# A change to a kernel

A Trainium2 kernel in raw Bass. Each change is traced through the code before it is run; then its result is given, and at the end why.

## The inputs

From the reference program:

~~~python
kernel_name = 'mk_flamingo_gated_d1_seqx_r4_356c52'
~~~

The reference program's inputs, by name, type and shape:

~~~text
x: float32 [32, 128, 512]
ctx_2048: float32 [32, 128, 512]
g_xattn: float32 [1]
g_ffn: float32 [1]
L0_xattn_q_w: float32 [512, 512]
L0_xattn_q_b: float32 [512]
L0_xattn_k_w: float32 [512, 512]
L0_xattn_k_b: float32 [512]
L0_xattn_v_w: float32 [512, 512]
L0_xattn_v_b: float32 [512]
L0_xattn_k_img_w: float32 [512, 512]
L0_xattn_k_img_b: float32 [512]
L0_xattn_v_img_w: float32 [512, 512]
L0_xattn_v_img_b: float32 [512]
L0_xattn_o_w: float32 [512, 512]
L0_xattn_o_b: float32 [512]
L0_xattn_norm_q_w: float32 [512]
L0_xattn_norm_k_w: float32 [512]
L0_xattn_norm_k_img_w: float32 [512]
L0_ffn_W_fc: float32 [2048, 512]
L0_ffn_W_proj: float32 [512, 2048]
~~~

## The kernel

This version passes the check below. Parts that the changes do not touch are left out, as marked.

~~~python
from contextlib import ExitStack
import concourse.bass as bass
from concourse import mybir
F32 = mybir.dt.float32
F16 = mybir.dt.float16
BF16 = mybir.dt.bfloat16
ALU = mybir.AluOpType
ACT = mybir.ActivationFunctionType
AX = mybir.AxisListType
RMAX = bass.bass_isa.ReduceOp.max
P = 128
LN_EPS = 1e-5
QK_EPS = 1e-6
FFN_EPS = 2.0 ** -23
TINY = 1e-30
GROUP = 64
TERNARY_CLIP = 1.001171767711639404296875e-08
X_SCALE = 2.0 ** 10
W_MAX = 2.0 ** 10
C_MAX = 2.0 ** 14
QK_SCALE = 2.0 ** 10
V_SCALE = 2.0 ** -18
LOG_P_SCALE = 9.70406052783923
R_MAX = 181.0
def gated_cross_attention_kernel(nc, x, ctx_t, gains, wq_t, wk_t, wv_t, wo_t, q_b, k_b, o_b, norm_q, norm_k, v_b,
                                 w_fc_t, w_proj_t, out):
    NT = x.shape[0]
    D = x.shape[2]
    C = D // P
    HID = w_fc_t.shape[2]
    M = HID // P
    HD = 32
    H = D // HD
    J = 4
    NG = NT // J
    R = 2 * P
    UP = 4
    LAG = 4
    NU = HID * D // (P * 512)
    TERN = 8
    TD = 5
    TABS = 6
    TAHEAD = 4
    assert C == 4 and M == 4 * UP and H == 16 and NT % J == 0 and J * TERN == 2 * NU
    stack = ExitStack()
    with stack:
        def sb(name, shape, dt=F32):
            return stack.enter_context(nc.sbuf_tensor(name, shape, dt))
        def sem(name):
            return stack.enter_context(nc.semaphore(name))
        def sems(name, n):
            return [sem(f"{name}{i}") for i in range(n)]
        banks = [stack.enter_context(nc.psum_tensor(f"bank{i}", [P, 512], F32)) for i in range(8)]
# ... lines 54 to 154 left out
        big = sb("big", [P, 4 * C * 512])
        stage = [big[:, s * 2048:(s + 1) * 2048] for s in range(4)]
        ht_hi, ht_lo = ([big[:, o + 4096 * i:o + 4096 * i + 2048].bitcast(F16) for i in range(2)] for o in (0, 2048))
        before_out = [out_sb[i // 2][:, i % 2 * 256:(i % 2 + 1) * 256].bitcast(BF16) for i in range(4)]
        abs_w = [sb(f"abs_w{i}", [P, 512], BF16)[:, :] for i in range(TABS - 2)] + before_out[0:2]
        t_scale = [sb(f"t_scale{i}", [P, 512], BF16)[:, :] for i in range(TD - 1)] + before_out[2:3]
        t_mask = [sb(f"t_mask{i}", [P, 512], BF16)[:, :] for i in range(TD - 1)] + before_out[3:4]
        vb_wide = x1[0][:, :].rearrange("p (c k) -> p c k", c=C)
        ob_in = x1[1]
        nk_in = x1[2]
        consts_ready = sem("consts_ready")
        zeros_ready = sem("zeros_ready")
        small_in = sem("small_in")
        stage_in = sems("stage_in", 4)
        w_top_part, w_top_spread, w_top_ready, w_scale_ready, w_hi_ready = (
            sem(n) for n in ("w_top_part", "w_top_spread", "w_top_ready", "w_scale_ready", "w_hi_ready"))
        w_lo_ready = sems("w_lo_ready", 4)
        w_step_ready = sem("w_step_ready")
        gain_ready, vb_ready, wov_done, setup_dve = (sem(n) for n in ("gain_ready", "vb_ready", "wov_done", "setup_dve"))
        abs_ready, sign_ready, gsum_done, tscale_ready, tmax_ready, tmask_ready, tsigned_ready, tern_ready = (
            sem(n) for n in ("abs_ready", "sign_ready", "gsum_done", "tscale_ready", "tmax_ready", "tmask_ready",
                             "tsigned_ready", "tern_ready"))
        fc_top_part, fc_top_spread, fc_top_ready, ffn_consts = (
            sem(n) for n in ("fc_top_part", "fc_top_spread", "fc_top_ready", "ffn_consts"))
        x_in = sems("x_in", 4)
        ctx_in = sems("ctx_in", 2)
        out_free = sems("out_free", 2)
        dve_step = sem("dve_step")
        ln1_ready, ln1_rstd_ready, xn_ready, xt_done, xhi_ready, xlo_ready = (
            sem(n) for n in ("ln1_ready", "ln1_rstd_ready", "xn_ready", "xt_done", "xhi_ready", "xlo_ready"))
        ctx_part_ready, ctx_spread, ctx_top_ready, ctx_step_ready, ctx_scale_ready, chi_ready, clo_ready = (
            sem(n) for n in ("ctx_part_ready", "ctx_spread", "ctx_top_ready", "ctx_step_ready", "ctx_scale_ready",
                             "chi_ready", "clo_ready"))
        q_done, k_done, v_done, o_done = (sem(n) for n in ("q_done", "k_done", "v_done", "o_done"))
        qraw_ready, kraw_ready, qss_ready, kss_ready = (
            sem(n) for n in ("qraw_ready", "kraw_ready", "qss_ready", "kss_ready"))
        qms_ready, qrms_ready, qn_ready, kms_ready, krms_ready, kn_ready = (
            sem(n) for n in ("qms_ready", "qrms_ready", "qn_ready", "kms_ready", "krms_ready", "kn_ready"))
        qt_done, kt_done, qhi_ready, qlo_ready, khi_ready, klo_ready, vhi_ready, vlo_ready = (
            sem(n) for n in ("qt_done", "kt_done", "qhi_ready", "qlo_ready", "khi_ready", "klo_ready", "vhi_ready",
                             "vlo_ready"))
        s_done = sem("s_done")
        top_ready, bias_ready, exp_ready, pt_done, phi_ready, plo_ready, pv_done = (
            sem(n) for n in ("top_ready", "bias_ready", "exp_ready", "pt_done", "phi_ready", "plo_ready", "pv_done"))
        pinv_ready, attn_ready, at_done, ahi_ready, alo_ready = (
            sem(n) for n in ("pinv_ready", "attn_ready", "at_done", "ahi_ready", "alo_ready"))
        xb_ready, x1_ready, ln2_ready, ln2_rstd_ready, x1n_ready, ft_done, fhi_ready, flo_ready = (
            sem(n) for n in ("xb_ready", "x1_ready", "ln2_ready", "ln2_rstd_ready", "x1n_ready", "ft_done", "fhi_ready",
                             "flo_ready"))
        up_done, relu_ready, hhi_ready, h_ready, hlo_ready, hh_ready, hsum_ready = (
            sem(n) for n in ("up_done", "relu_ready", "hhi_ready", "h_ready", "hlo_ready", "hh_ready", "hsum_ready"))
        hms_ready, hrms_ready, hgain_ready = (sem(n) for n in ("hms_ready", "hrms_ready", "hgain_ready"))
        hss_done = sem("hss_done")
        down_done, out_ready = (sem(n) for n in ("down_done", "out_ready"))
        block = stack.enter_context(nc.Block())
        def need(eng, s, n):
            if not isinstance(n, int) or n > 0:
                eng.wait_ge(s, n)
        def held(eng, n):
            if not isinstance(n, int):
                eng.compute_val(n)
            return n
        def piece(t, f):
            return UP * t - 2 * UP + f
        def pairs_before(g, j):
            return 2 * g + j // 2 - 1
        def last_slot(t):
            return isinstance(t, int) and t == NT - 1
        def units(t, place, tern):
            if not tern:
                return ()
            if t < 2:
                here = (place,) if t or place > 1 else () if place == 0 else (0, 1)
            else:
                here = (2 * place, 2 * place + 1) if place < 4 else ()
            return [TERN * t + n for n in here]
        def ternary_place(n):
            if n < NU:
                return w1[:, n // 4, (n % 4) * 512:(n % 4 + 1) * 512]
            return w2[:, n - NU, :]
        def ternary_stage(b):
            return (b, 2) if b < 4 else (2 + b % 2, 3 + (b - 4) // 2)
        @block.sync
        def _(sp):
            def load_tile(t, b):
                need(sp, xb_ready, t - 3)
                sp.dma_start(x_sb[b][:, :], x[bass.ds(t, 1), :, :]).then_inc(x_in[b], 16)
                need(sp, clo_ready, t - 1)
                sp.dma_start(ctx_sb[b % 2][:, :], ctx_t[bass.ds(t, 1), :, :]).then_inc(ctx_in[b % 2], 16)
            def load_ternary(b):
                if b < 4:
                    sp.wait_ge(w_lo_ready[b], 1)
                    if b == 3:
                        sp.wait_ge(wov_done, 1)
                else:
                    sp.wait_ge(sign_ready, 4 * (b - 2) + 4)
                s = ternary_stage(b)[0]
                src = w_fc_t[:, b, :] if b < 4 else w_proj_t[:, (b - 4) * 4:(b - 3) * 4, :]
                sp.dma_start(stage[s], src).then_inc(stage_in[s], 16)
            def store(t, i):
                sp.wait_ge(out_ready, t + 1)
                sp.dma_start(out[bass.ds(t, 1), :, :], out_sb[i % 2][:, :]).then_inc(out_free[i % 2], 16)
            sp.dma_start(x_sb[0][:, :], x[0:1, :, :]).then_inc(x_in[0], 16)
            sp.dma_start(ctx_sb[0][:, :], ctx_t[0:1, :, :]).then_inc(ctx_in[0], 16)
            for s, w in enumerate((wq_t, wk_t, wv_t, wo_t)):
                sp.dma_start(stage[s], w).then_inc(stage_in[s], 16)
                if s == 1:
                    for dst, src in ((gain_in, gains), (qb_sb, q_b), (kb_sb, k_b), (qk_norm, norm_q), (nk_in, norm_k),
                                     (ob_in, o_b), (vb_col, v_b)):
                        sp.dma_start(dst[:, :], src).then_inc(small_in, 16)
                    load_tile(1, 1)
            load_ternary(0)
            load_ternary(1)
            load_tile(2, 2)
            load_ternary(2)
            load_ternary(3)
            load_tile(3, 3)
            load_tile(4, 0)
            load_ternary(4)
            load_ternary(5)
            load_tile(5, 1)
            load_ternary(6)
            load_ternary(7)
            load_tile(6, 2)
            def round_of(g):
                for j in range(J):
                    t = J * g + j
                    if not isinstance(t, int) or t + 3 < NT:
                        load_tile(t + 3, (j + 3) % 4)
                    store(t - LAG, j)
            with sp.Fori(1, NG - 1) as g:
                round_of(g)
            round_of(NG - 1)
            for i in range(LAG):
                store(NT - LAG + i, i)
            for i in range(2):
                sp.wait_ge(out_free[i], 16 * (NT // 2 + 1))
        @block.tensor
        def _(pe):
            def transpose4(dst, src, done):
                for c in range(C):
                    last = nc.tensor.transpose(dst[:, c * P:(c + 1) * P], src[:, c * P:(c + 1) * P], ident[:, :])
                last.then_inc(done, 1)
            def project(dst, hi, lo, w, done):
                for c in range(C):
                    col = slice(c * P, (c + 1) * P)
                    nc.tensor.matmul(dst[:, :], hi[:, col], w_hi[w][:, c, :], start=(c == 0), stop=False)
                    nc.tensor.matmul(dst[:, :], hi[:, col], w_lo[w][:, c, :], start=False, stop=False)
                    last = nc.tensor.matmul(dst[:, :], lo[:, col], w_hi[w][:, c, :], start=False, stop=(c == C - 1))
                last.then_inc(done, 1)
            def spread(dst, column, done):
                nc.tensor.matmul(dst[:, 0:P], column.to_broadcast([P, P]), ident[:, :], start=True,
                                 stop=True).then_inc(done, 1)
            def ffn_up(g, j, f, dst, banks=1):
                t, i, n = J * g + j, (j // 2 + 1) % 2, UP * (j % 2) + f
                if n == 0:
                    pe.wait_ge(flo_ready, t)
                    need(pe, hms_ready, pairs_before(g, j))
                need(pe, relu_ready, piece(t, f) - banks + 1)
                for u in range(2):
                    m = 2 * n + u
                    half = slice(u * R, (u + 1) * R)
                    for c in range(C):
                        w = w1[:, c, m * P:(m + 1) * P]
                        nc.tensor.matmul(dst[:, half], w, ft_hi[i][:, c, :], start=(c == 0), stop=False)
                        last = nc.tensor.matmul(dst[:, half], w, ft_lo[i][:, c, :], start=False, stop=(c == C - 1))
                last.then_inc(up_done, 1)
            def ffn_down(g, j, p, dst, waits=1):
                i, sums = j // 2, j % 2 == 0 and p == (3 if waits == 4 else 1)
                if j % 2 == 0 and (p == 0 or waits == 4):
                    n = 2 * (3 - p) if waits == 4 else 0
                    pe.wait_ge(hlo_ready, piece(J * g + j, 0) - n)
                if sums:
                    pe.wait_ge(hsum_ready, (2 * UP - 1) * pairs_before(g, j))
                    pe.wait_ge(relu_ready, piece(J * g + j, 0))
                for m in range(4 * p, 4 * p + 4):
                    row = slice(m * R + j % 2 * P, m * R + j % 2 * P + P)
                    nc.tensor.matmul(dst[:, :], ht_hi[i][:, row], w2[:, m, :], start=(m == 0), stop=False)
                    last = nc.tensor.matmul(dst[:, :], ht_lo[i][:, row], w2[:, m, :], start=False, stop=(m == M - 1))
                    if p == 3 and m == M - 1:
                        last.then_inc(down_done, 1)
                    if sums:
                        square_sum(m % 4).then_inc(hss_done, 1)
            def square_sum(n):
                i, u = n // 2, n % 2
                return nc.tensor.matmul(up_ps[:, i:i + 1], hh_sum[:, u * R + i * P:u * R + (i + 1) * P], ones_col[:, :],
                                        start=(u == 0), stop=(u == 1))
            def ternary(n):
                pe.wait_ge(abs_ready, n + 1)
                need(pe, tscale_ready, n)
                need(pe, relu_ready, piece(n // TERN, 0))
                nc.tensor.matmul(up_ps[:, :], group_ones[:, :], abs_w[n % TABS], start=True, stop=True).then_inc(gsum_done, 1)
            def normed_rows(t, dst):
                pe.wait_ge(x1n_ready, t + 1)
                transpose4(dst, x1n, ft_done)
            def values_of(t, b):
                pe.wait_ge(plo_ready, 4 * t + b + 1)
                for u in range(4):
                    h = slice((4 * u + b) * HD, (4 * u + b + 1) * HD)
                    q = slice(u * P, (u + 1) * P)
                    nc.tensor.matmul(mix_ps[:, h], pt_hi[b % 2][:, q], v_hi[:, h], start=True, stop=False)
                    nc.tensor.matmul(mix_ps[:, h], pt_hi[b % 2][:, q], v_lo[:, h], start=False, stop=False)
                    last = nc.tensor.matmul(mix_ps[:, h], pt_lo[b % 2][:, q], v_hi[:, h], start=False, stop=True)
                last.then_inc(pv_done, 1)
            def probs_t(t, b):
                pe.wait_ge(exp_ready, 4 * t + b + 1)
                transpose4((tr_a, tr_b)[b % 2], p_sb[b], pt_done)
            def project_out(t):
                if isinstance(t, int) and t == 0:
                    pe.wait_ge(w_lo_ready[3], 1)
                pe.wait_ge(alo_ready, t + 1)
                project(o_ps, at_hi, at_lo, 3, o_done)
            def spread_weight(s, dst):
                pe.wait_ge(w_top_part, s + 1)
                if s == 0:
                    pe.wait_ge(ctx_top_ready, 1)
                else:
                    pe.wait_ge(w_top_ready, s)
                spread(dst, w_top[:, s:s + 1], w_top_spread)
            def constant_row():
                pe.wait_ge(vb_ready, 1)
                pe.wait_ge(stage_in[3], 16)
                for c in range(C):
                    last = nc.tensor.matmul(mix_ps[:, :], vb_wide[:, c, :], stage[3][:, c * D:(c + 1) * D], start=(c == 0),
                                            stop=(c == C - 1))
                last.then_inc(wov_done, 1)
            def slot(g, j, tern, up, down):
                t = J * g + j
                more, first = not last_slot(t), isinstance(t, int) and t == 0
                pe.wait_ge(qn_ready, t + 1)
                if first:
                    pe.wait_ge(xlo_ready, 1)
                else:
                    pe.wait_ge(alo_ready, t)
                transpose4(tr_a, qn, qt_done)
                if not first:
                    project_out(t - 1)
                pe.wait_ge(kn_ready, t + 1)
                if more:
                    pe.wait_ge(ctx_top_ready, t + 2)
                transpose4(tr_b, kn, kt_done)
                if down:
                    ffn_down(g, j, 0, mix_ps)
                if tern and t == 2:
                    pe.wait_ge(fc_top_part, 1)
                    spread(up_ps, fc_top[:, :], fc_top_spread)
                    pe.wait_ge(fc_top_ready, 1)
                for n in units(t, 0, tern):
                    ternary(n)
                if more:
                    pe.wait_ge(xn_ready, t + 2)
                    pe.wait_ge(qlo_ready, t + 1)
                    transpose4(tr_a, xn, xt_done)
                pe.wait_ge(qlo_ready, t + 1)
                pe.wait_ge(klo_ready, t + 1)
                pe.wait_ge(qraw_ready, t + 1)
                pe.wait_ge(kraw_ready, t + 1)
                pe.wait_ge(vlo_ready, t + 1)
                need(pe, x1_ready, t)
                for u in range(4):
                    col = slice(u * P, (u + 1) * P)
                    for n, (q, k) in enumerate(((qt_hi, kt_hi), (qt_hi, kt_lo), (qt_lo, kt_hi))):
                        for b in range(4):
                            row = slice(b * HD, (b + 1) * HD)
                            last = nc.tensor.matmul(score_ps[b][:, col], q[row, col], k[row, col], start=(n == 0),
                                                    stop=(n == 2))
                last.then_inc(s_done, 1)
                if first:
                    spread_weight(3, up_ps)
                    constant_row()
                    pe.wait_ge(w_top_ready, 4)
                if not first:
                    normed_rows(t - 1, tr_b)
                for p in range(1, 4):
                    if down:
                        ffn_down(g, j, p, mix_ps)
                    for n in units(t, p, tern):
                        ternary(n)
                if more:
                    pe.wait_ge(xlo_ready, t + 2)
                probs_t(t, 0)
                for n in units(t, 4, tern):
                    ternary(n)
                if up:
                    if tern:
                        pe.wait_ge(tscale_ready, TERN * t + TERN)
                        pe.wait_ge(tern_ready, NU)
                    ffn_up(g, j, 0, up_ps)
                need(pe, flo_ready, t)
                probs_t(t, 1)
                if more:
                    project(q_ps, xt_hi, xt_lo, 0, q_done)
                if down:
                    pe.wait_ge(out_ready, t - LAG + 1)
                elif first:
                    pe.wait_ge(setup_dve, 1)
                else:
                    pe.wait_ge(attn_ready, t)
                values_of(t, 0)
                probs_t(t, 2)
                values_of(t, 1)
                for n in units(t, 5, tern):
                    ternary(n)
                if up:
                    ffn_up(g, j, 1, up_ps)
                probs_t(t, 3)
                values_of(t, 2)
                if more:
                    pe.wait_ge(clo_ready, t + 2)
                    project(k_ps, ct_hi, ct_lo, 1, k_done)
                values_of(t, 3)
                for n in units(t, 6, tern):
                    ternary(n)
                if up:
                    ffn_up(g, j, 2, up_ps)
                if not (isinstance(t, int) and t + 2 >= NT):
                    pe.wait_ge(ctx_part_ready, t + 3)
                    spread(tr_b, ctx_part[:, :], ctx_spread)
                pe.wait_ge(attn_ready, t + 1)
                transpose4(tr_a, attn, at_done)
                if more:
                    project(v_ps, ct_hi, ct_lo, 2, v_done)
                for n in units(t, 7, tern):
                    ternary(n)
                if up:
                    ffn_up(g, j, 3, up_ps)
            pe.wait_ge(consts_ready, 5)
            pe.wait_ge(ctx_part_ready, 1)
            spread(tr_b, ctx_part[:, :], ctx_spread)
            pe.wait_ge(xn_ready, 1)
            transpose4(tr_a, xn, xt_done)
            spread_weight(0, tr_b)
            spread_weight(1, tr_b)
            pe.wait_ge(w_lo_ready[0], 1)
            pe.wait_ge(xlo_ready, 1)
            project(q_ps, xt_hi, xt_lo, 0, q_done)
            spread_weight(2, tr_b)
            pe.wait_ge(w_lo_ready[1], 1)
            pe.wait_ge(clo_ready, 1)
            project(k_ps, ct_hi, ct_lo, 1, k_done)
            pe.wait_ge(w_top_ready, 3)
            pe.wait_ge(ctx_part_ready, 2)
            spread(tr_b, ctx_part[:, :], ctx_spread)
            pe.wait_ge(w_lo_ready[2], 1)
            project(v_ps, ct_hi, ct_lo, 2, v_done)
            for j in range(J):
                slot(0, j, True, j >= 2, False)
            pe.wait_ge(tern_ready, 2 * NU)
            with pe.Fori(1, NG - 1) as g:
                for j in range(J):
                    slot(g, j, False, True, True)
            for j in range(J):
                slot(NG - 1, j, False, True, True)
            project_out(NT - 1)
            for p in range(4):
                ffn_down(NG, 0, p, mix_ps)
            pe.wait_ge(klo_ready, NT)
            normed_rows(NT - 1, tr_b)
            for p in range(4):
                ffn_down(NG, 1, p, tr_a)
            for j in range(2):
                for f in range(UP):
                    ffn_up(NG, j, f, score_ps[f], 4)
            pe.wait_ge(out_ready, NT - 3)
            for p in range(4):
                ffn_down(NG, 2, p, mix_ps, 4)
            pe.wait_ge(out_ready, NT - 2)
            for p in range(4):
                ffn_down(NG, 3, p, tr_a)
        @block.scalar
        def _(act):
            def copy_hi(dst, src, done, scale=1.0):
                nc.scalar.activation(dst, src, ACT.Copy, scale=scale).then_inc(done, 1)
            def x_hi(t):
                act.wait_ge(xt_done, t + 1)
                need(act, q_done, t)
                copy_hi(xt_hi[:, :], tr_a[:, :], xhi_ready)
            def context_hi(t, par):
                act.wait_ge(ctx_scale_ready, t + 1)
                need(act, v_done, t)
                nc.scalar.activation(ct_hi[:, :], ctx_sb[par][:, :], ACT.Identity,
                                     scale=ctx_scale[:, :]).then_inc(chi_ready, 1)
            def square_sum(t, raw, raw_ready, n, total, done):
                act.wait_ge(raw_ready, t + 1)
                need(act, done, t)
                nc.scalar.activation(square_out[n][:, :], raw[:, :], ACT.Square,
                                     accum_out=total[:, :]).then_inc(done, 1)
            def v_hi_of(t):
                act.wait_ge(v_done, t + 1)
                need(act, pv_done, 4 * t)
                copy_hi(v_hi[:, :], v_ps[:, :], vhi_ready, V_SCALE)
            def relu_hi(g, j, f, src):
                t = J * g + j
                k = piece(t, f)
                n = UP * (j % 2) + f
                act.wait_ge(up_done, k + 1)
                need(act, h_ready, k - 1)
                need(act, hhi_ready, k - 1)
                nc.scalar.activation(relu_sb[f % 2][:, :], src[:, :], ACT.Relu, scale=relu_scale[:, :]).then_inc(relu_ready, 1)
                act.wait_ge(relu_ready, k + 1)
                nc.scalar.activation(ht_hi[(j // 2 + 1) % 2][:, n * 512:(n + 1) * 512], relu_sb[f % 2][:, :],
                                     ACT.Square).then_inc(hhi_ready, 1)
            def squares(g, j, f):
                k, n = piece(J * g + j, f), UP * (j % 2) + f
                act.wait_ge(h_ready, k + 1)
                if n == 0:
                    need(act, hss_done, 4 * pairs_before(g, j))
                    dst = hh_sum
                else:
                    need(act, hsum_ready, (2 * UP - 1) * pairs_before(g, j) + max(0, n - 2))
                    dst = hh_sb[f % 2]
                nc.scalar.activation(dst[:, :], h_sb[f % 2][:, :], ACT.Square).then_inc(hh_ready, 1)
            def ternary(n):
                if n >= 2 * NU:
                    return
                s, loads = ternary_stage(n // 4)
                if n % 4 == 0:
                    act.wait_ge(stage_in[s], 16 * loads)
                src = stage[s][:, (n % 4) * 512:(n % 4 + 1) * 512]
                need(act, gsum_done, n - TABS + 1)
                need(act, tmask_ready, n - TABS + 1)
                nc.scalar.activation(abs_w[n % TABS], src, ACT.Abs, scale=2.0).then_inc(abs_ready, 1)
                nc.scalar.activation(ternary_place(n), src, ACT.Sign).then_inc(sign_ready, 1)
            def normed_hi(t, j):
                act.wait_ge(ft_done, t + 1)
                nc.scalar.activation(ft_hi[j // 2][:, :, j % 2 * P:(j % 2 + 1) * P],
                                     tr_b[:, :].rearrange("p (c t) -> p c t", c=C), ACT.Copy).then_inc(fhi_ready, 1)
# ... lines 582 to 592 left out
            def probs_hi(t, b):
                act.wait_ge(pt_done, 4 * t + b + 1)
                need(act, pv_done, 4 * t + b - 1)
                copy_hi(pt_hi[b % 2][:, :], (tr_a, tr_b)[b % 2][:, :], phi_ready)
            def weight_hi(s):
                act.wait_ge(w_scale_ready, s + 1)
                nc.scalar.activation(w_hi[s][:, :, :].rearrange("p c n -> p (c n)"), stage[s], ACT.Identity,
                                     scale=w_scale[:, s:s + 1]).then_inc(w_hi_ready, 1)
            def slot(g, j, tern, up, down):
# ... lines 602 to 611 left out
                if more and not first:
                    context_hi(t + 1, (j + 1) % 2)
                for n in units(t, 0, tern):
                    ternary(n + TAHEAD)
                if more:
                    x_hi(t + 1)
                if first:
                    context_hi(1, 1)
                exps(t, 0)
                for n in units(t, 1, tern):
                    ternary(n + TAHEAD)
                exps(t, 1)
                if first:
                    weight_hi(3)
                if not first:
                    normed_hi(t - 1, (j - 1) % J)
                for n in units(t, 2, tern):
                    ternary(n + TAHEAD)
                exps(t, 2)
                probs_hi(t, 0)
                exps(t, 3)
                for n in units(t, 3, tern):
                    ternary(n + TAHEAD)
                probs_hi(t, 1)
                if up:
# ... lines 637 to 639 left out
                    squares(g, j, 0)
                for n in units(t, 4, tern):
                    ternary(n + TAHEAD)
                probs_hi(t, 2)
                if more:
# ... lines 645 to 648 left out
                if up:
                    squares(g, j, 1)
                for n in units(t, 5, tern):
                    ternary(n + TAHEAD)
                if more:
                    square_sum(t + 1, k_raw, kraw_ready, 1, k_ss, kss_ready)
                if up:
                    relu_hi(g, j, 2, up_ps)
                for n in units(t, 6, tern):
                    ternary(n + TAHEAD)
                act.wait_ge(at_done, t + 1)
                need(act, o_done, t)
# ... lines 661 to 665 left out
                if up:
                    relu_hi(g, j, 3, up_ps)
                for n in units(t, 7, tern):
                    ternary(n + TAHEAD)
            for s in range(3):
                weight_hi(s)
# ... lines 672 to 679 left out
            for n in range(TAHEAD):
                ternary(n)
            v_hi_of(0)
            for j in range(J):
# ... lines 684 to 698 left out
        def _(dve):
            def sub_lo(dst, src, hi, hi_ready, n, done):
                dve.wait_ge(hi_ready, n)
                nc.vector.tensor_tensor(dst, src, hi, ALU.subtract).then_inc(done, 1)
            def row_stats(src, raw, mv, pair, done, n):
                first = held(dve, 4 * n + 1)
                nc.vector.bn_stats(raw[:, :], src).then_inc(done, 1)
                dve.wait_ge(consts_ready, 5)
                dve.wait_ge(done, first)
                nc.vector.bn_aggr(mv[:, :], raw[:, :]).then_inc(done, 1)
                dve.wait_ge(done, 4 * n + 2)
                nc.vector.tensor_scalar(pair[:, 0:1], mv[:, 0:1], -1.0, None, ALU.mult).then_inc(done, 1)
                nc.vector.tensor_scalar(pair[:, 1:2], mv[:, 1:2], LN_EPS, X_SCALE ** -2, ALU.add,
                                        ALU.mult).then_inc(done, 1)
            def x_stats(t, b, times):
                dve.wait_ge(x_in[b], 16 * times)
                need(dve, xn_ready, t)
                row_stats(x_sb[b][:, :], ln1_raw, ln1_mv, ln1_in, ln1_ready, t)
            def context_max(t, par, times):
                dve.wait_ge(ctx_in[par], 16 * times)
                need(dve, ctx_spread, t)
                nc.vector.tensor_reduce(ctx_part[:, :], ctx_sb[par][:, :], AX.X, ALU.max,
                                        apply_absolute_value=True).then_inc(ctx_part_ready, 1)
            def context_top(t):
                dve.wait_ge(ctx_spread, t + 1)
                need(dve, ctx_step_ready, 3 * t)
                nc.vector.tensor_reduce(ctx_top[:, :], tr_b[:, 0:P], AX.X, ALU.max).then_inc(ctx_top_ready, 1)
            def output_scale(par, top):
                return nc.vector.tensor_scalar(o_unscale[par][:, :], top[:, :], TINY, o_unscale0[:, :], ALU.max, ALU.mult)
            def context_scale(t, par):
                dve.wait_ge(ctx_top_ready, t + 1)
                need(dve, chi_ready, t)
                need(dve, clo_ready, t)
                need(dve, kraw_ready, t)
                need(dve, x1_ready, t - 1)
                nc.vector.tensor_scalar(ctx_step[:, :], ctx_top[:, :], TINY, 1.0 / C_MAX, ALU.max,
                                        ALU.mult).then_inc(ctx_step_ready, 1)
                nc.vector.tensor_scalar(k_unscale[:, :], ctx_top[:, :], TINY, k_unscale0[:, :], ALU.max,
                                        ALU.mult).then_inc(ctx_step_ready, 1)
                if isinstance(t, int) and t == 0:
                    nc.vector.tensor_copy(ctx_top0[:, :], ctx_top[:, :]).then_inc(ctx_step_ready, 1)
                else:
                    output_scale(par, ctx_top).then_inc(ctx_step_ready, 1)
                dve.wait_ge(ctx_step_ready, 3 * t + 3)
                nc.vector.reciprocal(ctx_scale[:, :], ctx_step[:, :]).then_inc(ctx_scale_ready, 1)
            def x_lo(t):
                need(dve, q_done, t)
                sub_lo(xt_lo[:, :], tr_a[:, :], xt_hi[:, :], xhi_ready, t + 1, xlo_ready)
            def context_lo(t, par):
                dve.wait_ge(chi_ready, t + 1)
                dve.wait_ge(ctx_scale_ready, t + 1)
                need(dve, v_done, t)
                nc.vector.scalar_tensor_tensor(out=ct_lo[:, :], in0=ctx_sb[par][:, :], scalar=ctx_scale[:, :],
                                               in1=ct_hi[:, :], op0=ALU.mult, op1=ALU.subtract).then_inc(clo_ready, 1)
            def q_out(t):
                dve.wait_ge(q_done, t + 1)
                need(dve, qn_ready, t)
                nc.vector.scalar_tensor_tensor(out=q_raw[:, :], in0=q_ps[:, :], scalar=q_unscale[:, :], in1=qb_sb[:, :],
                                               op0=ALU.mult, op1=ALU.add).then_inc(qraw_ready, 1)
            def k_out(t):
                dve.wait_ge(k_done, t + 1)
                need(dve, kn_ready, t)
                nc.vector.scalar_tensor_tensor(out=k_raw[:, :], in0=k_ps[:, :], scalar=k_unscale[:, :], in1=kb_sb[:, :],
                                               op0=ALU.mult, op1=ALU.add).then_inc(kraw_ready, 1)
            def k_norm(t):
                dve.wait_ge(krms_ready, t + 1)
                need(dve, kt_done, t)
                nc.vector.scalar_tensor_tensor(out=kn[:, :], in0=k_raw[:, :], scalar=k_rms[:, :], in1=qk_norm[:, :],
                                               op0=ALU.mult, op1=ALU.mult).then_inc(kn_ready, 1)
            def v_lo_of(t):
                dve.wait_ge(vhi_ready, t + 1)
                need(dve, pv_done, 4 * t)
                nc.vector.scalar_tensor_tensor(out=v_lo[:, :], in0=v_ps[:, :], scalar=V_SCALE, in1=v_hi[:, :],
                                               op0=ALU.mult, op1=ALU.subtract).then_inc(vlo_ready, 1)
            def hidden(g, j, f):
                k = piece(J * g + j, f)
                dve.wait_ge(relu_ready, k + 1)
                need(dve, hh_ready, k - 1)
                need(dve, hlo_ready, k - 1)
                nc.vector.tensor_tensor(h_sb[f % 2][:, :], relu_sb[f % 2][:, :], relu_sb[f % 2][:, :],
                                        ALU.mult).then_inc(h_ready, 1)
            def hidden_lo(g, j, f):
                k = piece(J * g + j, f)
                n = UP * (j % 2) + f
                i = (j // 2 + 1) % 2
                dve.wait_ge(h_ready, k + 1)
                sub_lo(ht_lo[i][:, n * 512:(n + 1) * 512], h_sb[f % 2][:, :], ht_hi[i][:, n * 512:(n + 1) * 512], hhi_ready,
                       k + 1, hlo_ready)
            def ffn_out(g, j, src):
                dve.wait_ge(down_done, J * g + j - LAG + 1)
                dve.wait_ge(hgain_ready, pairs_before(g, j))
                dve.wait_ge(out_free[j % 2], 16 * (2 * g - 1 + j // 2))
                nc.vector.scalar_tensor_tensor(out=out_sb[j % 2][:, :], in0=src[:, :], scalar=h_gain[:, j % 2:j % 2 + 1],
                                               in1=x1[j][:, :], op0=ALU.mult, op1=ALU.add).then_inc(out_ready, 1)
            def hidden_mean_square(g, j):
                n = pairs_before(g, j)
                dve.wait_ge(hss_done, 4 * n)
                nc.vector.tensor_scalar(h_ms[:, :], up_ps[:, 0:2], ms_scale[:, :], FFN_EPS, ALU.mult,
                                        ALU.add).then_inc(hms_ready, 1)
            def ternary(n):
                dve.wait_ge(gsum_done, n + 1)
                need(dve, tsigned_ready, n - TD + 1)
                nc.vector.tensor_scalar(t_scale[n % TD], up_ps[:, :], 0.5 / GROUP, TERNARY_CLIP, ALU.mult,
                                        ALU.max).then_inc(tscale_ready, 1)
                dve.wait_ge(tscale_ready, n + 1)
                need(dve, tern_ready, n - TD + 1)
                nc.vector.tensor_tensor(t_mask[n % TD], abs_w[n % TABS], t_scale[n % TD], ALU.is_gt).then_inc(tmask_ready, 1)
                if n < NU:
                    need(dve, tmax_ready, n)
                    nc.vector.tensor_tensor(scale_top[:, :], scale_top[:, :], t_scale[n % TD], ALU.max).then_inc(tmax_ready, 1)
            def normed_lo(t, j):
                dve.wait_ge(fhi_ready, t + 1)
                col = slice(j % 2 * P, (j % 2 + 1) * P)
                nc.vector.tensor_tensor(ft_lo[j // 2][:, :, col], tr_b[:, :].rearrange("p (c t) -> p c t", c=C),
                                        ft_hi[j // 2][:, :, col], ALU.subtract).then_inc(flo_ready, 1)
            def score_top(t, b):
                if b == 0:
                    dve.wait_ge(s_done, t + 1)
                    need(dve, exp_ready, 4 * t)
                nc.vector.tensor_reduce(s_top[:, b:H:4], score_ps[b][:, :].rearrange("p (u k) -> p u k", k=P), AX.X,
                                        ALU.max).then_inc(top_ready, 1)
                dve.wait_ge(top_ready, 4 * t + b + 1)
                nc.vector.tensor_scalar(exp_bias[:, b:H:4], s_top[:, b:H:4], neg_exp_scale[:, :], LOG_P_SCALE, ALU.mult,
                                        ALU.add).then_inc(bias_ready, 1)
            def probs_lo(t, b):
                need(dve, pv_done, 4 * t + b - 1)
                sub_lo(pt_lo[b % 2][:, :], (tr_a, tr_b)[b % 2][:, :], pt_hi[b % 2][:, :], phi_ready, 4 * t + b + 1, plo_ready)
            def x1_out(t, j):
                dve.wait_ge(o_done, t + 1)
                dve.wait_ge(xb_ready, t + 1)
                nc.vector.scalar_tensor_tensor(out=x1[j][:, :], in0=o_ps[:, :], scalar=o_unscale[j % 2][:, :], in1=xb[:, :],
                                               op0=ALU.mult, op1=ALU.add).then_inc(x1_ready, 1)
            def x1_stats(t, j):
                dve.wait_ge(x1_ready, t + 1)
                need(dve, x1n_ready, t)
                row_stats(x1[j][:, :], ln2_raw, ln2_mv, ln2_in, ln2_ready, t)
            def attention(t):
                dve.wait_ge(pv_done, 4 * t + 4)
                dve.wait_ge(pinv_ready, t + 1)
                need(dve, at_done, t)
                nc.vector.tensor_tensor(attn[:, :].rearrange("p (h d) -> p h d", d=HD),
                                        mix_ps[:, :].rearrange("p (h d) -> p h d", d=HD),
                                        p_inv[:, :].unsqueeze(2).to_broadcast([P, H, HD]), ALU.mult).then_inc(attn_ready, 1)
            step = [0]
            def chain(ins):
                step[0] += 1
                ins.then_inc(dve_step, 1)
                dve.wait_ge(dve_step, step[0])
            def weight_max(s):
                dve.wait_ge(stage_in[s], 16)
                nc.vector.tensor_reduce(w_top[:, s:s + 1], stage[s], AX.X, ALU.max,
                                        apply_absolute_value=True).then_inc(w_top_part, 1)
            def weight_scale(s, spread):
                dve.wait_ge(w_top_spread, s + 1)
                nc.vector.tensor_reduce(w_top_all[:, s:s + 1], spread[:, 0:P], AX.X, ALU.max).then_inc(w_top_ready, 1)
                dve.wait_ge(w_top_ready, s + 1)
                nc.vector.tensor_scalar(w_step[:, s:s + 1], w_top_all[:, s:s + 1], TINY, 1.0 / W_MAX, ALU.max,
                                        ALU.mult).then_inc(w_step_ready, 1)
                dve.wait_ge(w_step_ready, s + 1)
                nc.vector.reciprocal(w_scale[:, s:s + 1], w_step[:, s:s + 1]).then_inc(w_scale_ready, 1)
            def weight_lo(s):
                dve.wait_ge(w_scale_ready, s + 1)
                dve.wait_ge(w_hi_ready, s + 1)
                nc.vector.scalar_tensor_tensor(out=w_lo[s][:, :, :].rearrange("p c n -> p (c n)"), in0=stage[s],
                                               scalar=w_scale[:, s:s + 1],
                                               in1=w_hi[s][:, :, :].rearrange("p c n -> p (c n)"), op0=ALU.mult,
                                               op1=ALU.subtract).then_inc(w_lo_ready[s], 1)
            def output_constants():
                weight_scale(3, up_ps)
                dve.wait_ge(gain_ready, 1)
                chain(nc.vector.tensor_tensor(tmp_c[:, 0:1], w_step[:, 2:3], w_step[:, 3:4], ALU.mult))
                chain(nc.vector.tensor_scalar(o_unscale0[:, :], tmp_c[:, 0:1], gain[:, 0:1], 1.0 / (V_SCALE * C_MAX), ALU.mult,
                                              ALU.mult))
                chain(output_scale(0, ctx_top0))
            def constant_row():
                dve.wait_ge(wov_done, 1)
                chain(nc.vector.tensor_tensor(o_const[:, :], mix_ps[:, :], ob_in[:, :], ALU.add))
                chain(nc.vector.tensor_scalar(o_const[:, :], o_const[:, :], gain[:, 0:1], None, ALU.mult))
                nc.vector.memset(tmp_c[:, 2:3], 0.0).then_inc(setup_dve, 1)
            def next_stats(t, g, j):
                x_stats(t, j % 4, g + 1 + j // J)
                context_max(t, j % 2, 2 * g + 1 + j // 2)
            def ffn_scales():
                dve.wait_ge(fc_top_spread, 1)
                nc.vector.tensor_reduce(fc_top_all[:, :], up_ps[:, 0:P], AX.X, ALU.max).then_inc(fc_top_ready, 1)
                dve.wait_ge(fc_top_ready, 1)
                chain(nc.vector.tensor_scalar(tmp_c[:, 1:2], fc_top_all[:, :], D * X_SCALE / R_MAX, None, ALU.mult))
                chain(nc.vector.reciprocal(relu_scale[:, :], tmp_c[:, 1:2]))
                chain(nc.vector.tensor_scalar(tmp_c[:, 1:2], fc_top_all[:, :], D / R_MAX, None, ALU.mult))
                chain(nc.vector.tensor_tensor(h_unscale[:, :], tmp_c[:, 1:2], tmp_c[:, 1:2], ALU.mult))
                chain(nc.vector.tensor_tensor(tmp_c[:, 0:1], h_unscale[:, :], h_unscale[:, :], ALU.mult))
                chain(nc.vector.tensor_scalar(ms_scale[:, :], tmp_c[:, 0:1], 1.0 / HID, None, ALU.mult))
                nc.vector.tensor_tensor(out_gain[:, :], h_unscale[:, :], gain[:, 1:2], ALU.mult).then_inc(ffn_consts, 1)
            def slot(g, j, tern, up, down):
                t = J * g + j
                more, first = not last_slot(t), isinstance(t, int) and t == 0
                started = isinstance(t, int) and t == 2
                two_more = not (isinstance(t, int) and t + 2 >= NT)
                need(dve, s_done, t)
                sub_lo(qt_lo[:, :], tr_a[:, :], qt_hi[:, :], qhi_ready, t + 1, qlo_ready)
                if up and not started:
                    hidden_lo(g, j - 1, 3)
                if not first:
                    x1_out(t - 1, (j - 1) % J)
                sub_lo(kt_lo[:, :], tr_b[:, :], kt_hi[:, :], khi_ready, t + 1, klo_ready)
                if first:
                    weight_max(3)
                    x_lo(1)
                    output_constants()
                if more:
                    context_scale(t + 1, (j + 1) % 2)
                if started:
                    ffn_scales()
                if not first:
                    x1_stats(t - 1, (j - 1) % J)
                for n in units(t, 0, tern):
                    ternary(n)
                if more:
                    if not first:
                        context_lo(t + 1, (j + 1) % 2)
                        x_lo(t + 1)
                for b in range(4):
                    score_top(t, b)
                    for n in units(t, b, tern and b > 0):
                        ternary(n)
                if first:
                    context_lo(1, 1)
                    weight_lo(3)
                    constant_row()
                if down and j % 2 == 0:
                    hidden_mean_square(g, j)
                if two_more and not tern:
                    next_stats(t + 2, g, j + 2)
                if not first:
                    normed_lo(t - 1, (j - 1) % J)
                if down:
                    ffn_out(g, j, mix_ps)
                probs_lo(t, 0)
                if two_more and tern:
                    next_stats(t + 2, g, j + 2)
                for n in units(t, 4, tern):
                    ternary(n)
                probs_lo(t, 1)
                if up:
                    hidden(g, j, 0)
                    hidden_lo(g, j, 0)
                if more:
                    q_out(t + 1)
                probs_lo(t, 2)
                for n in units(t, 5, tern):
                    ternary(n)
                if up:
                    hidden(g, j, 1)
                probs_lo(t, 3)
                if up:
                    hidden_lo(g, j, 1)
                dve.wait_ge(exp_ready, 4 * t + 4)
                need(dve, attn_ready, t)
                nc.vector.reciprocal(p_inv[:, :], p_sum[:, :]).then_inc(pinv_ready, 1)
                if more:
                    k_out(t + 1)
                attention(t)
                if more:
                    k_norm(t + 1)
                for n in units(t, 6, tern):
                    ternary(n)
                if up:
                    hidden(g, j, 2)
                    hidden_lo(g, j, 2)
                if two_more:
                    context_top(t + 2)
                need(dve, o_done, t)
                sub_lo(at_lo[:, :], tr_a[:, :], at_hi[:, :], ahi_ready, t + 1, alo_ready)
                if more:
                    v_lo_of(t + 1)
                for n in units(t, 7, tern):
                    ternary(n)
                if up:
                    hidden(g, j, 3)
                if isinstance(t, int) and t == 1:
                    dve.wait_ge(tmax_ready, NU)
                    nc.vector.tensor_reduce(fc_top[:, :], scale_top[:, :], AX.X, ALU.max).then_inc(fc_top_part, 1)
            nc.vector.memset(ones_col[:, :], 1.0).then_inc(consts_ready, 1)
            nc.vector.memset(minus_half[:, :], -0.5).then_inc(consts_ready, 1)
            chain(nc.vector.memset(scale_top[:, :], 0.0))
            chain(nc.vector.memset(group_ones[:, :], 0.0))
            for r in range(0, P, GROUP):
                nc.vector.memset(group_ones[r:r + GROUP, r:r + GROUP], 1.0).then_inc(consts_ready, 1)
            for i in range(2):
                nc.vector.memset(tmp_c[:, i:i + 1], 0.0).then_inc(out_free[i], 16)
            dve.wait_ge(consts_ready, 5)
# ... lines 990 to 1047 left out
        def _(pool):
# ... lines 1049 to 1058 left out
            def rms(t, ss, ss_ready, ms, ms_ready, scale, out_rms, done, used):
                count, before = held(pool, t + 1), held(pool, t)
                pool.wait_ge(consts_ready, 5)
                pool.wait_ge(ss_ready, count)
                need(pool, used, before)
                nc.gpsimd.tensor_scalar(ms[:, :], ss[:, :], scale ** -2 / D, QK_EPS * scale ** -2, ALU.mult,
                                        ALU.add).then_inc(ms_ready, 1)
                pool.wait_ge(ms_ready, count)
                nc.gpsimd.tensor_tensor(out_rms[:, :], ms[:, :], minus_half[:, 0:1], ALU.pow).then_inc(done, 1)
            def x_norm(t, b):
                need(pool, xt_done, t)
                norm_rows(t, x_sb[b][:, :], ln1_in, ln1_ready, ln1_rstd, ln1_rstd_ready, xn[:, :], xn_ready)
            def q_norm(t):
                rms(t, q_ss, qss_ready, q_ms, qms_ready, QK_SCALE, q_rms, qrms_ready, qn_ready)
                count, before = held(pool, t + 1), held(pool, t)
                pool.wait_ge(consts_ready, 5)
                pool.wait_ge(qrms_ready, count)
                need(pool, qt_done, before)
                nc.gpsimd.tensor_scalar(qn[:, :], q_raw[:, :], q_rms[:, :], 1.0, ALU.mult, ALU.mult).then_inc(qn_ready, 1)
            def k_rms_of(t):
                rms(t, k_ss, kss_ready, k_ms, kms_ready, 1.0, k_rms, krms_ready, kn_ready)
            def hidden_sum(g, j, f):
                n = UP * (j % 2) + f
                if n == 0:
                    return
                pool.wait_ge(hh_ready, piece(J * g + j, f) + 1)
                need(pool, hsum_ready, (2 * UP - 1) * pairs_before(g, j) + n - 1)
                nc.gpsimd.tensor_tensor(hh_sum[:, :], hh_sum[:, :], hh_sb[f % 2][:, :], ALU.add).then_inc(hsum_ready, 1)
            def hidden_gain(g, j):
                n = held(pool, pairs_before(g, j))
                t = J * g + j
                pool.wait_ge(hms_ready, n)
                nc.gpsimd.tensor_tensor(h_rms[:, :], h_ms[:, :], minus_half[:, :], ALU.pow).then_inc(hrms_ready, 1)
                pool.wait_ge(consts_ready, 5)
                pool.wait_ge(hrms_ready, n)
                nc.gpsimd.tensor_scalar(h_gain[:, :], h_rms[:, :], out_gain[:, :], 1.0, ALU.mult,
                                        ALU.mult).then_inc(hgain_ready, 1)
            def ternary(n):
                pool.wait_ge(sign_ready, n + 1)
                pool.wait_ge(tscale_ready, n + 1)
                nc.gpsimd.tensor_tensor(ternary_place(n), ternary_place(n), t_scale[n % TD], ALU.mult).then_inc(tsigned_ready, 1)
                pool.wait_ge(tsigned_ready, n + 1)
                pool.wait_ge(tmask_ready, n + 1)
                nc.gpsimd.tensor_tensor(ternary_place(n), ternary_place(n), t_mask[n % TD], ALU.mult).then_inc(tern_ready, 1)
            def x1_norm(t, j):
                need(pool, ft_done, t)
                norm_rows(t, x1[j][:, :], ln2_in, ln2_ready, ln2_rstd, ln2_rstd_ready, x1n[:, :], x1n_ready)
            def rows_plus_constant(t, j):
                need(pool, x1_ready, t)
                nc.gpsimd.tensor_tensor(xb[:, :], x_sb[j][:, :], o_const[:, :], ALU.add).then_inc(xb_ready, 1)
            def slot(g, j, tern, up, down):
# ... lines 1110 to 1116 left out
                if not first:
                    rows_plus_constant(t, j)
                for n in units(t, 0, tern):
                    ternary(n)
                if down and j % 2 == 0:
                    hidden_gain(g, j)
                for p in range(1, 4):
                    for n in units(t, p, tern):
                        ternary(n)
                if first:
                    pool.wait_ge(setup_dve, 1)
# ... lines 1128 to 1130 left out
                for p in range(4, 6):
                    for n in units(t, p, tern):
                        ternary(n)
                if up:
                    hidden_sum(g, j, 0)
# ... lines 1136 to 1139 left out
                if more:
                    k_rms_of(t + 1)
                for n in units(t, 6, tern):
                    ternary(n)
                if up:
                    hidden_sum(g, j, 2)
                for n in units(t, 7, tern):
                    ternary(n)
            nc.gpsimd.memset(ident[:, :], 0.0).then_inc(zeros_ready, 1)
            pool.wait_ge(zeros_ready, 1)
# ... lines 1150 to 1169 left out
def kernel(x, ctx_2048, g_xattn, g_ffn, L0_xattn_q_w, L0_xattn_q_b, L0_xattn_k_w, L0_xattn_k_b, L0_xattn_v_w,
# ... lines 1171 to 1175 left out
    def chunks(w_t):
        return np.ascontiguousarray(w_t.reshape(-1, P, w_t.shape[1]).transpose(1, 0, 2))
    def rows(v):
        return np.ascontiguousarray(np.broadcast_to(np.asarray(v).reshape(1, -1), (P, np.asarray(v).size)))
# ... lines 1180 to 1195 left out
    args = {n: nc.dram_tensor(f"in_{n}", a.shape, mybir.dt.from_np(a.dtype), kind="ExternalInput").ap()
            for n, a in ins.items()}
    out = nc.dram_tensor("out", x.shape, F32, kind="ExternalOutput").ap()
# ... lines 1199 to 1202 left out
~~~

## The check

Each version is built for the chip and then run in the instruction-level simulator with its race detector on. The run must end, and the outputs must be finite and agree with the reference within bounds. A version can fail by a data race, a semaphore race, a deadlock, NaN or inf, wrong values, a read of memory that it has not written, or a refusal by the build. The simulator fills memory that was never written with NaN and refuses most reads of bytes that still belong to an earlier tile.

## Change 1, to the kernel above

~~~diff
--- before.py
+++ after.py
@@ -226,7 +226,7 @@
             if t < 2:
                 here = (place,) if t or place > 1 else () if place == 0 else (0, 1)
             else:
-                here = (2 * place, 2 * place + 1) if place < 4 else ()
+                here = ((0,), (1, 2), (3, 4), (5, 6), (), (), (), (7,))[place]
             return [TERN * t + n for n in here]
         def ternary_place(n):
             if n < NU:
@@ -342,7 +342,7 @@
             def ternary(n):
                 pe.wait_ge(abs_ready, n + 1)
                 need(pe, tscale_ready, n)
-                need(pe, relu_ready, piece(n // TERN, 0))
+                need(pe, relu_ready, piece(n // TERN, 3 if n % TERN == 7 else 0))
                 nc.tensor.matmul(up_ps[:, :], group_ones[:, :], abs_w[n % TABS], start=True, stop=True).then_inc(gsum_done, 1)
             def normed_rows(t, dst):
                 pe.wait_ge(x1n_ready, t + 1)
@@ -437,7 +437,7 @@
                     ternary(n)
                 if up:
                     if tern:
-                        pe.wait_ge(tscale_ready, TERN * t + TERN)
+                        pe.wait_ge(tscale_ready, TERN * t + TERN - 1)
                         pe.wait_ge(tern_ready, NU)
                     ffn_up(g, j, 0, up_ps)
                 need(pe, flo_ready, t)
@@ -477,6 +477,8 @@
                 for n in units(t, 7, tern):
                     ternary(n)
                 if up:
+                    if tern:
+                        pe.wait_ge(tscale_ready, TERN * t + TERN)
                     ffn_up(g, j, 3, up_ps)
             pe.wait_ge(consts_ready, 5)
             pe.wait_ge(ctx_part_ready, 1)
@@ -901,18 +903,18 @@
                 if not first:
                     x1_out(t - 1, (j - 1) % J)
                 sub_lo(kt_lo[:, :], tr_b[:, :], kt_hi[:, :], khi_ready, t + 1, klo_ready)
+                if started:
+                    ffn_scales()
+                for n in units(t, 0, tern):
+                    ternary(n)
                 if first:
                     weight_max(3)
                     x_lo(1)
                     output_constants()
                 if more:
                     context_scale(t + 1, (j + 1) % 2)
-                if started:
-                    ffn_scales()
                 if not first:
                     x1_stats(t - 1, (j - 1) % J)
-                for n in units(t, 0, tern):
-                    ternary(n)
                 if more:
                     if not first:
                         context_lo(t + 1, (j + 1) % 2)
~~~

### Trace

1. The hunks, in order.
   - `units`: for t = 2, 3 the offsets per place become (0), (1,2), (3,4), (5,6), none, none, none, (7). All four engine programs use this list.
   - PE `ternary`: for `n % TERN == 7` the `relu_ready` count becomes `piece(t, 3)`; bank `up_ps`.
   - PE slot: the wait before `ffn_up` 0 falls to `TERN * t + TERN - 1`. A wait for `TERN * t + TERN` is added before `ffn_up` 3.
   - DVE slot: `ffn_scales` and the place-0 units move ahead of `weight_max(3)`, `output_constants`, `context_scale` and `x1_stats`.

2. Constants: D=512 and HID=2048, so NU=16, giving 32 units. Slots 2 and 3 own 16..23 and 24..31. The eight offsets each appear once, in ascending order. The DVE place-0 units in the score loop are switched off by `tern and b > 0`, so none is doubled. Units reach every engine in one order.

3. Does DVE stall in slot 0, where PE spreads weight 3 before its ternary units? At t=0, place 0 gives `()` and units 0,1 sit at place 1. The moved loop is empty there, so that order is unchanged.

4. Slot 1, unit 8. DVE now waits `gsum_done` 9 before `context_scale(2)`. Before that matmul PE needs `alo_ready` 1, `kn_ready` 2 and `ctx_top_ready` 3, all produced by DVE in slot 0, plus `qn_ready` 2 from Pool. Abs 8 was issued by ACT in slot 0, place 4. DVE also needs `tsigned_ready` 4 and `tern_ready` 4, from Pool's slot 0. Nothing waits on `context_scale(2)`. Closed.

5. Slot 2, `ffn_scales`. PE spreads `fc_top` right after the `kn` transposes, needing `fc_top_part` 1 from the end of DVE slot 1, and `ctx_top_ready` 4 from the same slot. Before overwriting `up_ps`, `fc_top_part` stands behind `tmax_ready` 16, hence behind unit 15's read. PE then waits `fc_top_ready` 1 before unit 16. The `chain` numbers are taken in trace order and remain consistent.

6. `up_ps` in slot 2. Unit 22 is read by DVE, giving `tscale_ready` 23, and the wait before `ffn_up` 0 is 16+7=23. Pieces 1 and 2 wait `relu_ready` 1 and 2. Unit 23 waits `piece(2,3)`=3, so ACT has finished reading piece 2. `ffn_up` 3 waits `tscale_ready` 24, after DVE's read. Unit 24 waits `relu_ready` 4. In slot 3 the counts are 31, then 7, then 32. The Trainium skill's PSUM page makes two engines on one bank and quadrant a collision; every handover here carries a completion count. For t < 2 the new count is negative and drops out, with no relu yet issued.

7. Is there a cycle around unit 23? PE holds `ffn_up` 3 for DVE unit 23, which follows `context_top`, `at_lo` and `v_lo_of(t + 1)`. PE issues the context spread, `at_done` and `v_done` before place 7. The ACT `at_done` wait precedes `relu_hi` 3. The `v_hi_of(t + 1)` call is in omitted lines. The printed ACT tail after `relu_hi` 3 holds only place 7, and nothing printed puts the call behind that relu. `hidden` 2 precedes unit 23, giving the `h_ready` that relu 3 needs.

8. Abs lookahead: place 0 of slot 2 makes 20, place 1 makes 21,22, place 2 makes 23,24, place 3 makes 25,26, place 7 makes 27. PE unit 22 at place 3 needs abs 23, made at place 1; unit 23 needs 24, made at place 2. ACT unit 24 needs gsum and tmask 19, thus unit 18, at place 1. Unit 26 needs 21, thus unit 20, at place 2. Slot 3 makes 28 to 31 by place 2; the further call with 32 returns.

9. Loads: batch 6 waits `sign_ready` 20, reached at the end of slot 1. Its queue predecessor waits `clo_ready` 4, from `context_lo(3)`, before the slot-2 scores. Batch 7 waits 24, reached at ACT place 2, and is needed in slot 3.

10. Pool: DVE unit 22 needs `tsigned_ready` 18, Pool unit 17 at place 1. Unit 28 needs `tern_ready` 24; Pool does unit 23 at place 7 of slot 2. The `out_sb` aliases, w2 and stages 2,3 stay guarded by PE's `tern_ready` 32 before the loop; `ht_hi[0]` and `ht_lo[0]` use stages 0,1, finished after unit 7.

11. No fault is found. The riskiest new access is unit 23's matmul into `up_ps` between relu pieces, closed by `piece(n // TERN, 3 ...)` and the added `tscale_ready` wait. The remaining risk is the unseen place of `v_hi_of`. Forecast: it passes.

Verdict before the run: it passes the check (chance of passing: 88 in 100).

### Result

The version passed the check.

## Why change 1 passed

A near version deadlocked:

~~~text
DeadlockException: Deadlock detected!
simulate(): machine quiescent with 5 timeline(s) still parked — deadlock:
  Core 0: DVE waits for PE, PE waits for DVE.
  The program has branches, so an instruction said to be still to come may never run.
  Core 0: DVE is stuck at I-6127 (EventSemaphore, just before kernel.py:803): gsum_done (Sem123) is 16 and must be >= 17. PE I-758 (Matmult, kernel.py:346) would add 1, but comes 1 instruction after I-757, where PE is stuck; 15 more instructions would add to it.
[cut]
~~~

From that version to this one:

~~~diff
--- before.py
+++ after.py
@@ -904,4 +904,6 @@
                     x1_out(t - 1, (j - 1) % J)
                 sub_lo(kt_lo[:, :], tr_b[:, :], kt_hi[:, :], khi_ready, t + 1, klo_ready)
+                if started:
+                    ffn_scales()
                 for n in units(t, 0, tern):
                     ternary(n)
@@ -912,6 +914,4 @@
                 if more:
                     context_scale(t + 1, (j + 1) % 2)
-                if started:
-                    ffn_scales()
                 if not first:
                     x1_stats(t - 1, (j - 1) % J)
~~~

The place most likely to break is the start of slot 2, where PE and DVE meet over `up_ps`. PE runs `spread(up_ps, fc_top[:, :], fc_top_spread)`, then `pe.wait_ge(fc_top_ready, 1)`, and only then unit 16. The increment of `fc_top_ready` comes from DVE's `ffn_scales()`. Unit 16 on DVE begins with `dve.wait_ge(gsum_done, n + 1)`, which is 17.

In this version `if started: ffn_scales()` stands directly before the place-0 units, so DVE reduces the spread and raises `fc_top_ready` before it waits for 17.

In the near version the units were already moved up, but `ffn_scales()` stayed after `context_scale`. DVE stopped at unit 16 and PE stopped before it. The message shows this: `gsum_done` is 16 and must be >= 17, and PE I-758, the Matmult that would add 1, comes one instruction after I-757, where PE is stuck. That I-757 is the `fc_top_ready` wait is likely; the cut message does not name its semaphore. The deciding rule is that each engine runs its own instruction stream in written order, so DVE's wait for 17 cannot be met while the `fc_top_ready` increment that PE needs first stands behind that same wait on DVE.

On a chip. No chip run of this version is shown, and a pass in the simulator leaves that open.

The trace in hindsight. The forecast was right. Step 5 decided it: it gives PE's spread, the `fc_top_ready` wait and unit 16 in order. It does not say outright that DVE's `ffn_scales()` must precede DVE's unit 16; step 1 records that both moved. Recounted and holding: 23 before `ffn_up` 0, `piece(2,3)` = 3, `tscale_ready` 24, `sign_ready` 20 and 24, `tern_ready` 24. Two sentences are false, though neither changes the forecast. Step 4 says that nothing waits on `context_scale(2)`, but ACT's `context_hi(2)` and DVE's `context_lo(2)` wait for its `ctx_scale_ready`; unit 8 is safe because its abs was issued in slot 0, ahead of that `context_hi`. Step 7 says that `hidden` 2 gives the `h_ready` that relu 3 needs, but `need(act, h_ready, k - 1)` with k = 3 asks for 2, which `hidden` 1 gives; it too precedes unit 23. Step 7 rested on left-out lines for the place of `v_hi_of(t + 1)` on ACT; the pass settles that doubt for the simulator, as it does for the `up_ps` handovers of step 6.

To carry over. When a block of waits is moved earlier on one engine, check that every increment the other engine needs before answering those waits is still issued ahead of them.
